# A change to a kernel

A Trainium2 kernel in raw Bass. Each change is traced through the code before it is run; then its result is given, and at the end why.

## The inputs

From the reference program:

~~~python
kernel_name = 'mk_adaln_ffn_d2_seqx_r4_14c0d7'
~~~

The reference program's inputs, by name, type and shape:

~~~text
x: float32 [8, 256, 256]
cond_8: float32 [8, 8]
L0_cond_W_base: float32 [256, 256]
L0_cond_b_base: float32 [256]
L0_cond_As: float32 [8, 16, 256]
L0_cond_Bs: float32 [8, 256, 16]
L0_ffn_ln_g: float32 [256]
L0_ffn_ln_b: float32 [256]
L0_ffn_aw1: float32 [256, 1024]
L0_ffn_ab1: float32 [1024]
L0_ffn_aw2: float32 [1024, 256]
L0_ffn_ab2: float32 [256]
L0_ffn_gate_w: float32 [256, 6]
L0_ffn_gate_b: float32 [6]
L0_ffn_ew1: float32 [6, 256, 512]
L0_ffn_eb1: float32 [6, 512]
L0_ffn_ew2: float32 [6, 512, 256]
L0_ffn_eb2: float32 [6, 256]
L0_ffn_gens: float32 [4, 256, 256]
L0_ffn_gc_w: float32 [512, 1]
L0_ffn_gc_b: float32 [1]
L1_cond_weight: float32 [8, 256, 256]
L1_cond_mask: float32 [256, 256]
L1_cond_bias: float32 [256]
L1_ffn_router_w: float32 [256, 14]
L1_ffn_rms_w: float32 [14, 256]
L1_ffn_w1: float32 [14, 256, 512]
L1_ffn_w2: float32 [14, 512, 256]
L1_ffn_rms_w_s: float32 [2, 256]
L1_ffn_w1_s: float32 [2, 256, 512]
L1_ffn_w2_s: float32 [2, 512, 256]
~~~

## The kernel

This version passes the check below. Parts that the changes do not touch are left out, as marked.

~~~python
import math
from contextlib import ExitStack
import concourse.bass as bass
import numpy as np
from concourse import mybir
F32 = mybir.dt.float32
I32 = mybir.dt.int32
U32 = mybir.dt.uint32
ALU = mybir.AluOpType
ACT = mybir.ActivationFunctionType
AX = mybir.AxisListType
P = 128
B, TOK, D = 8, 256, 256
T = B * TOK
NT = T // P
PER_BATCH = TOK // P
KC = D // P
HID = 512
HC = HID // P
UNIT = KC * HID + HC * D
W2_AT = KC * HID
SLOTS = 16
TOPK = 2
BLK = 512
NBLK = T // BLK
# ... lines 26 to 34 left out
DENSE_BEFORE = (1, 2)
EXPERTS = (6, 14)
DENSE_SLOT = (8, 0)
EXPERT_SLOT = (10, 2)
def routed_tiles(n_experts):
    return (TOPK * T + n_experts * (P - 1)) // P
TILES = tuple(routed_tiles(e) for e in EXPERTS)
# ... lines 42 to 62 left out
for _name, _n in (("ab1", 2 * HC), ("gate_w", KC * EXPERTS[0]),
                  ("router_w", KC * EXPERTS[1]), ("rms", SLOTS * KC)):
# ... lines 65 to 90 left out
class Chain:
    def __init__(self, eng, sem, per):
        self.eng, self.sem, self.per = eng, sem, per
        self.base, self.k = 0, 0
    def start(self, item):
        self.base, self.k = item * self.per, 0
# ... lines 97 to 100 left out
    def wait(self):
        self.eng.wait_ge(self.sem, self.base + self.k)
    def then(self, instruction):
        self.did(instruction)
        self.wait()
def after(eng, sem, step, lag, back, per=1):
# ... lines 107 to 109 left out
def two_layers(nc, x_rows, x_cols, cond, lora, rows, cols, units0, units1, eb1, eb2, gens, gens_t,
               w1c, mask1c, consts, identity2, out):
    ctx = ExitStack()
    with ctx:
# ... lines 114 to 120 left out
        units = sb("units", [P, SLOTS, UNIT])
# ... lines 122 to 126 left out
        scan_on = sb("scan_on", [P, max(EXPERTS), NT])
        row = sb("row", [P, NROWS])
        col = sb("col", [P, NCOLS])
        crep = sb("crep", [P, B])
        c2 = sb("c2", [P, B])
        ring = sb("ring", [P, 4096])
        half = sb("half", [P, 1])
        abel_dot = sb("abel_dot", [P, NT])
        logits = sb("logits", [P, NT, 16])
        top = sb("top", [P, NT, 8])
        top_i = sb("top_i", [P, NT, 8], U32)
        gate_w8 = sb("gate_w8", [P, TOPK, NT])
        pos_i = sb("pos_i", [P, TOPK, NT], I32)
        table = sb("table", [P, 2, max(TILES)], I32)
        small = sb("small", [P, 32])
        small_i = sb("small_i", [P, 12], I32)
        row_sum = sb("row_sum", [P, 2])
        neg_mean = sb("neg_mean", [P, 2])
        sq_sum = sb("sq_sum", [P, 2])
        var = sb("var", [P, 2])
        rstd = sb("rstd", [P, 2])
        inv = sb("inv", [P, NT])
        rot_dot = sb("rot_dot", [P, 2])
        gate = sb("gate", [P, 2])
        def cn(name):
            at, n = CONSTS[name]
            return con[:, at:at + n]
        ident, upper, ones, lane_mask, iota_e, iota_t = (
            cn(n) for n in ("ident", "upper", "ones", "lanes", "iota_e", "iota_t"))
        def r(name):
            at, n = ROWS[name]
            return row[:, at:at + n]
        def cl(name):
            at, n = COLS[name]
            return col[:, at:at + n]
        ab1 = cl("ab1")
# ... lines 163 to 169 stand in the diff
        v, at = cut(at, 2 * D)
        c_row = v.rearrange("p (s d) -> p s d", s=2)
        v, at = cut(at, 2 * D)
        g_row = v.rearrange("p (s d) -> p s d", s=2)
        v, at = cut(at, 2 * D)
        x_t = v.rearrange("p (s k t) -> p s k t", s=2, k=KC)
        v, at = cut(at, 2 * D)
        m_col = v.rearrange("p (s k t) -> p s k t", s=2, k=KC)
        v, at = cut(at, 2 * D)
        less = v.rearrange("p (s d) -> p s d", s=2)
        v, at = cut(at, 2 * D)
        act_junk, dve_junk = v[:, 0:D], v[:, D:2 * D]
        assert at + D <= 4096
        zeros = ring[:, 4096 - D:4096]
        hid_col = ring[:, :].rearrange("p (c t) -> p c t", c=2 * HC)
        at = 0
        q_row = z_all[:, NT - 2:NT, :]
        v, at = cut(at, 2 * D)
        q_col = v.rearrange("p (s k t) -> p s k t", s=2, k=KC)
        v, at = cut(at, 2 * HID)
        q_hidc = v.rearrange("p (s c t) -> p s c t", s=2, c=HC)
        v, at = cut(at, 2 * D)
        q_out = v.rearrange("p (s d) -> p s d", s=2)
        v, at = cut(at, 2 * W2_AT)
        q_w1 = v.rearrange("p (s n) -> p s n", s=2)
        assert at <= 4096
        flat = units[:, :, :].rearrange("p s n -> p (s n)")
        def mats(slot):
            return units[:, slot, :].rearrange("p (g k c) -> p g k c", g=GENS, k=KC)
        A_, AT_, A2_, TR_, PU_, V_ = (mats(s) for s in range(6))
        weff = units[:, 6:8, :].rearrange("p s n -> p (s n)").rearrange("p (b k o) -> p b k o", b=B, k=KC)
        eb1_col = sb("eb1_col", [P, EXPERTS[0] * HC])
        eb2_sb = z_all[:, 0:EXPERTS[0], :].rearrange("p e d -> p (e d)")
        wbot = units[:, 14:16, :].rearrange("p s n -> p (s n)").rearrange("p (b k o) -> p b k o", b=B, k=KC)
        cond_w = [weff, wbot]
        abel = units[:, 6:8, :].rearrange("p s n -> p (s n)").rearrange("p (t d) -> p t d", t=NT)
# ... lines 206 to 221 left out
        for l, (slot, at) in enumerate(((7, EXPERTS[0] * HID - UNIT), (15, 0))):
# ... lines 223 to 238 left out
        s_unit1 = [sem(f"unit1_{i}_loaded") for i in range(SLOTS)]
# ... lines 240 to 268 left out
        s_rms = sem("unit_scaled")
        class Layer:
            pass
        L = []
        for l in range(2):
# ... lines 274 to 293 left out
            y.w1 = sem(f"first_weights_copied{l}")
# ... lines 295 to 334 left out
        EARLY = EXPERTS[0]
        UNITS1_FIRST = (12, 13)
        UNITS1_EARLY = (0, 1, 2, 3, 4, 5)
        UNITS1_LATE = (6, 7, 10, 11, 14, 15)
# ... lines 339 to 345 left out
        def _(sp):
# ... lines 347 to 385 left out
            def routed(l):
                y = L[l]
                all_scattered(sp, y)
                def step(st):
                    if st.has(0):
                        s, t = st.slot(0), st.tile(0)
                        after(sp, y.qt, st, 0, 2)
                        sp.dma_start(q_row[:, s, :], queue[l][bass.ds(t * P, P), :]).then_inc(y.qload[s], 16)
                    if l == 0 and st.i is None and 2 <= st.k < 2 + NWCHUNK:
                        load_masked(st.k - 2)
                    if st.has(STORE_LAG):
                        s, t = st.slot(STORE_LAG), st.tile(STORE_LAG)
                        sp.wait_ge(y.oc, t + 1)
                        sp.dma_start(answer[l][bass.ds(t * P, P), :], q_out[:, s, :]).then_inc(y.ostore[s], 16)
# ... lines 400 to 402 left out
            for s in UNITS1_FIRST:
                sp.dma_start(units[:, s, :], units1[s]).then_inc(s_unit1[s], 16)
# ... lines 405 to 415 left out
            for s in UNITS1_EARLY:
                sp.dma_start(units[:, s, :], units1[s]).then_inc(s_unit1[s], 16)
# ... lines 418 to 421 left out
            for s in (8, 9):
                sp.dma_start(units[:, s, :], units1[s]).then_inc(s_unit1[s], 16)
# ... lines 424 to 426 left out
            for s in UNITS1_LATE:
                if s == SLOTS - 1:
                    sp.wait_ge(L[1].route, ROUTE_STEPS[1])
                sp.dma_start(units[:, s, :], units1[s]).then_inc(s_unit1[s], 16)
            routed(1)
            out_v = out.rearrange("(n p) d -> n p d", p=P)
            def store(st):
                if st.has(0):
# ... lines 435 to 439 left out
                    sp.dma_start(out_v[bass.ds(t, 1), :, :].rearrange("a p d -> (a p) d"),
                                 res[:, bass.ds(t, 1), :].rearrange("p a d -> p (a d)")).then_inc(s_out[s], 16)
# ... lines 442 to 445 left out
        def _(pool):
            nc.gpsimd.memset(half[:, :], -0.5).then_inc(s_zero, 1)
            pool.wait_ge(s_zero, 2)
            def entry(l):
                y, q = L[l], ENTRY_LAG[l]
                powers = Chain(pool, y.pow, POW_STEPS[l])
                def step(st):
# ... lines 453 to 458 left out
                    powers.then(nc.gpsimd.tensor_scalar(var[:, s:s + 1], sq_sum[:, s:s + 1], 1.0 / D,
                                                        (1e-5, 1.1920929e-07)[l], ALU.mult, ALU.add))
                    powers.did(nc.gpsimd.tensor_tensor(rstd[:, s:s + 1], var[:, s:s + 1], half[:, :], ALU.pow))
                    if l == 1:
                        powers.wait()
                        powers.did(nc.gpsimd.tensor_tensor(inv[:, t:t + 1], var[:, s:s + 1], rstd[:, s:s + 1], ALU.mult))
                    if l == 0:
                        pool.wait_ge(s_x[t // GROUP], 16)
                        nc.gpsimd.tensor_tensor(res[:, t, :], c_row[:, s, :], res[:, t, :], ALU.add).then_inc(s_res, 1)
# ... lines 468 to 471 left out
            def scatter(l):
# ... lines 473 to 476 left out
                for t in range(NT):
                    for k in range(TOPK):
                        nc.gpsimd.indirect_dma_start(
                            queue[l], bass.IndirectOffsetOnAxis(pos_i[:, k, t:t + 1].bitcast(U32), 0),
                            z_all[:, t, :], None).then_inc(y.scat[t >= EARLY], 16)
            def mask_weights():
                pool.wait_ge(s_rc, 2)
                nc.gpsimd.tensor_tensor(kron.rearrange("p (b t) -> p b t", t=LANES),
                                        lane_mask.unsqueeze(1).broadcast_to([P, B, LANES]),
                                        crep[:, :].unsqueeze(2).broadcast_to([P, B, LANES]), ALU.mult).then_inc(s_kron, 1)
                pool.wait_ge(s_wc, 32 * NWCHUNK)
                for q in range(NWCHUNK):
                    nc.gpsimd.tensor_tensor(wch[q], wch[q], mch[q], ALU.mult).then_inc(s_wmul, 1)
            def gather(l):
# ... lines 491 to 497 left out
                for t in range(NT):
                    for k in range(TOPK):
                        to = z_all[:, t, :] if k == 0 else second[:, t, :]
                        nc.gpsimd.indirect_dma_start(
                            to, None, answer[l],
                            bass.IndirectOffsetOnAxis(pos_i[:, k, t:t + 1].bitcast(U32), 0)).then_inc(y.gather[t // GROUP], 16)
# ... lines 504 to 512 left out
        def _(act):
# ... lines 514 to 563 left out
            def route_exp(l):
# ... lines 565 to 568 left out
                if l == 1:
                    e = scratch[l][:, 1, 0:NT * EXPERTS[1]]
                    nc.scalar.activation(e, e, ACT.Exp).then_inc(y.expd, 1)
            def ranks(l):
                y = L[l]
                act.wait_ge(y.rank, 2)
                for a, bank in ((4, 1), (5, 0)):
                    n = NT * EXPERTS[l]
                    nc.scalar.copy(scratch[l][:, a, 0:n], ps[bank][:, 0:n]).then_inc(y.ranked, 1)
            def exponentials():
# ... lines 579 to 585 left out
                turns = act.value_load(small_i[0:1, 1:2], min_val=1, max_val=100)
# ... lines 587 to 611 left out
            def dense(l, blocks, after_routed, between=None):
                y = L[l]
                if l == 0 and not after_routed:
                    act.wait_ge(y.norm, NT)
                    act.wait_ge(s_res, NT)
                if after_routed:
                    for s in range(2):
                        act.wait_ge(y.ostore[s], 16 * ((TILES[l] + 1 - s) // 2))
                def one(i):
                    for c in range(2 * HC):
                        if between and c == RANK_AT[l]:
                            between(l)
                        act.wait_ge(y.dh, 2 * HC * i + c + 1)
                        if l == 0 and not after_routed and c == 2 * HC - 1:
                            act.wait_ge(s_qzero[0], 16)
                        if l == 0:
                            nc.scalar.activation(hid_col[:, c, :], ps[HID_BANKS[l][c % 4]][:, :], ACT.Gelu,
                                                 bias=ab1[:, c:c + 1]).then_inc(y.da, 1)
                        else:
                            nc.scalar.activation(hid_col[:, c, :], ps[HID_BANKS[l][c % 4]][:, :], ACT.Silu).then_inc(y.da, 1)
                        if l == 0 and not after_routed and c >= GENS:
                            scale(A_, 7, c - GENS)
                    if between and RANK_AT[l] == 2 * HC:
                        between(l)
                if len(blocks) == 1:
                    one(blocks[0])
                else:
                    with act.Fori(blocks[0], blocks[-1] + 1) as i:
                        one(i)
# ... lines 641 to 643 left out
            dense(0, range(DENSE_BEFORE[0]), False, ranks)
            exponentials()
            routed(0)
            dense(0, range(DENSE_BEFORE[0], NBLK), True)
            entry(1)
            route_exp(1)
            dense(1, [0], False, ranks)
            dense(1, range(1, DENSE_BEFORE[1]), False)
            routed(1)
            dense(1, range(DENSE_BEFORE[1], NBLK), True)
        @block.vector
        def _(dve):
            V = nc.vector
            def prepare():
# ... lines 658 to 663 left out
                V.tensor_scalar(c2[:, :], crep[:, :], 2.0, None, ALU.mult).then_inc(s_prep, 1)
                dve.wait_ge(s_prep, 4)
                for b in range(B):
                    V.tensor_scalar(bsw[:, b, :], bsT, c2[:, b:b + 1], None, ALU.mult).then_inc(s_bsw, 1)
                for b in range(B):
                    dve.wait_ge(s_weffmm, b + 1)
                    V.tensor_tensor(weff[:, b, :, :].rearrange("p k o -> p (k o)"), ps[b % 4][:, :], wbaseT,
                                    ALU.add).then_inc(s_weff, 1)
# ... lines 672 to 674 left out
            def entry(l):
                y, q = L[l], ENTRY_LAG[l]
                stat = Chain(dve, y.stat, ROW_STEPS[l])
                E = EXPERTS[l]
                def step(st):
                    if st.has(q + 2):
# ... lines 681 to 683 left out
                        if l == 0:
                            V.scalar_tensor_tensor(z_all[:, t, :], g_row[:, s, :], rstd[:, s:s + 1], r("ln_b"),
                                                   ALU.mult, ALU.add).then_inc(y.norm, 1)
                        else:
                            V.tensor_scalar(z_all[:, t, :], c_row[:, s, :], rstd[:, s:s + 1], None, ALU.mult
                                            ).then_inc(y.norm, 1)
                    if st.has(q + 4):
                        s, t = st.slot(q + 4), st.tile(q + 4)
                        dve.wait_ge(y.lg, t + 1)
                        if l == 0:
                            V.tensor_tensor(logits[:, t, 0:E], ps[7][:, 0:E], r("gate_b")[:, 0:E], ALU.add).then_inc(y.lgc, 1)
                        else:
                            dve.wait_ge(y.pow, (t + 1) * POW_STEPS[1])
                            V.tensor_scalar(logits[:, t, 0:E], ps[6][:, 0:E], inv[:, t:t + 1], None, ALU.mult).then_inc(y.lgc, 1)
# ... lines 698 to 701 left out
                    if l == 1 and st.has(2):
# ... lines 703 to 705 left out
                        V.scalar_tensor_tensor(res[:, t, :], less[:, s, :], gate[:, s:s + 1], res[:, t, :],
                                               ALU.mult, ALU.add).then_inc(s_x1, 1)
                    if st.has(q):
# ... lines 709 to 713 left out
                        if l == 0:
                            after(dve, s_res, st, q, 2)
                            stat.then(V.scalar_tensor_tensor(c_row[:, s, :], ps[t % 4][:, 0:D], 1.0, r("b_base"),
                                                             ALU.mult, ALU.add, accum_out=row_sum[:, s:s + 1]))
                            stat.then(V.tensor_scalar(neg_mean[:, s:s + 1], row_sum[:, s:s + 1], -1.0 / D, None, ALU.mult))
                            stat.did(V.scalar_tensor_tensor(g_row[:, s, :], c_row[:, s, :], neg_mean[:, s:s + 1], r("ln_g"),
                                                            ALU.add, ALU.mult))
                        else:
                            stat.did(V.tensor_tensor(c_row[:, s, :], ps[3 + s][:, 0:D], r("bias1"), ALU.add))
# ... lines 723 to 729 left out
                    if l == 1 and st.has(1):
# ... lines 731 to 734 left out
                        V.scalar_tensor_tensor(dve_junk, ps[(1, 7)[s]][:, 0:D], 1.0, r("gate_nonabel"),
                                               ALU.mult, ALU.mult, accum_out=rot_dot[:, s:s + 1]).then_inc(s_dot, 1)
# ... lines 737 to 745 left out
            def route(l):
                y, E = L[l], EXPERTS[l]
# ... lines 748 to 770 left out
                ch.then(V.tensor_tensor(both, first, other, ALU.add))
                assert ch.k == BOTH_STEP
                return ch, te, et, both, tot, first, other, cum, e2, den, w_a, w_b
            def queues(l, begun):
                y, E, NQ = L[l], EXPERTS[l], TILES[l]
                ch, te, et, both, tot, first, other, cum, e2, den, w_a, w_b = begun
                dve.wait_ge(y.expd, 1 + l)
                if l == 0:
                    ch.then(V.tensor_scalar(den, e2, 1.0, None, ALU.add))
                    ch.then(V.reciprocal(gate_w8[:, 0, :], den))
                    ch.then(V.tensor_tensor(gate_w8[:, 1, :], e2, gate_w8[:, 0, :], ALU.mult))
                else:
                    ch.then(V.tensor_reduce(den, te(tot), AX.X, ALU.add))
                    ch.then(V.reciprocal(w_a, den))
                    ch.then(V.tensor_tensor(w_b, e2, w_a, ALU.mult))
                    ch.then(V.tensor_tensor(den, w_a, w_b, ALU.add))
                    ch.then(V.tensor_scalar(den, den, 1e-9, None, ALU.add))
                    ch.then(V.reciprocal(e2, den))
                    ch.then(V.tensor_tensor(gate_w8[:, 0, :], w_a, e2, ALU.mult))
                    ch.then(V.tensor_tensor(gate_w8[:, 1, :], w_b, e2, ALU.mult))
                dve.wait_ge(y.ranked, 2)
                in_tile, before = (scratch[l][:, a, 0:NT * E] for a in (4, 5))
                ch.then(V.tensor_copy(et(tot), in_tile.rearrange("p (t e) -> p e t", e=E)))
                ch.then(V.tensor_tensor_scan(cum, scan_on[:, 0:E, :].rearrange("p e t -> p (e t)"), tot, 0.0,
                                             ALU.mult, ALU.add))
                count = et(cum)[:, :, NT - 1:NT].rearrange("p e a -> p (e a)")
                tiles_i, tiles, ends, start = (small_e[:, a, 0:E] for a in range(4))
                tiles_i = tiles_i.bitcast(I32)
                ch.then(V.tensor_scalar(tiles_i, count, float(P - 1), None, ALU.add))
                ch.then(V.tensor_scalar(tiles_i, tiles_i, 7, None, ALU.logical_shift_right))
                ch.then(V.tensor_copy(tiles, tiles_i))
                ch.then(V.tensor_tensor_scan(ends, scan_on[:, 0, 1:2].broadcast_to([P, E]), tiles, 0.0, ALU.mult, ALU.add))
                ch.then(V.tensor_tensor(start, ends, tiles, ALU.subtract))
                ch.then(V.tensor_scalar(start, start, float(P), None, ALU.mult))
                ch.then(V.tensor_tensor(cum, cum, tot, ALU.subtract))
                ch.then(V.tensor_tensor(et(cum), et(cum), start.unsqueeze(2).broadcast_to([P, E, NT]), ALU.add))
                ch.then(V.tensor_tensor(te(tot), te(before), cum.rearrange("p (e t) -> p t e", t=NT), ALU.add))
                for k, v in enumerate((first, other)):
                    ch.then(V.tensor_tensor(te(v), te(v), te(tot), ALU.mult))
                    ch.then(V.tensor_reduce(cum[:, k * NT:(k + 1) * NT], te(v), AX.X, ALU.add))
                    ch.then(V.tensor_copy(pos_i[:, k, :], cum[:, k * NT:(k + 1) * NT]))
                at_or_before = scratch[l][:, 0:3, :].rearrange("p a n -> p (a n)")[:, 0:NQ * E].rearrange("p (q e) -> p q e", e=E)
                ch.then(V.tensor_tensor(at_or_before, iota_t[:, 0:NQ].unsqueeze(2).broadcast_to([P, NQ, E]),
                                        ends.unsqueeze(1).broadcast_to([P, NQ, E]), ALU.is_ge))
                expert = scratch[l][:, 3, 64:64 + NQ]
# ... lines 816 to 822 stand in the diff
                n = GENS // 2
                V.tensor_reduce(small[:, at + half * n * KC:at + (half + 1) * n * KC],
                                v[:, half * n:(half + 1) * n].rearrange("p g k c -> p (g k) c"), AX.X, ALU.add,
                                apply_absolute_value=True).then_inc(s_norm, 1)
            def largest_norms():
                dve.wait_ge(s_norm, 4)
                for power in range(2):
                    at = 4 + power * GENS * KC
                    V.tensor_reduce(small[:, power:power + 1], small[:, at:at + GENS * KC], AX.X, ALU.max).then_inc(s_norm, 1)
            def largest_of_all():
                dve.wait_ge(s_normt, 1)
                V.tensor_reduce(small[0:2, 2:3], ps[5][0:2, 0:P], AX.X, ALU.max).then_inc(s_norm, 1)
                dve.wait_ge(s_norm, NORM_STEPS - 1)
                V.tensor_scalar(small[0:2, 24:26], ident[0:2, 0:2], small[0:2, 2:3], None, ALU.mult).then_inc(s_norm, 1)
            def scaling():
                dve.wait_ge(s_allmax, 1)
                n = Chain(dve, s_norm, 32)
                n.start(0)
                n.k = NORM_STEPS
                e1, e2, t, s1, s2 = (small_i[:, a:a + 1] for a in (4, 5, 0, 2, 3))
                n.then(V.tensor_scalar(small_i[:, 4:6], ps[5][:, 0:2].bitcast(I32), 16, None, ALU.logical_shift_right))
                n.then(V.scalar_tensor_tensor(t, e2, 4.0, e1, ALU.mult, ALU.add))
                n.then(V.tensor_scalar(t, t, LOG_ONE * (9 - 5 * 127) + LOG_SLACK - 1.0, 9.0 * LOG_ONE, ALU.add, ALU.max))
                n.then(V.tensor_scalar(t, t, 60 * 9.0 * LOG_ONE, 57.0, ALU.min, ALU.mult))
                n.then(V.tensor_scalar(small_i[:, 1:2], t, 16, None, ALU.logical_shift_right))
                n.did(V.tensor_scalar(s1, small_i[:, 1:2], -1.0, 127.0, ALU.mult, ALU.add))
                n.then(V.tensor_scalar(s2, small_i[:, 1:2], -2.0, 127.0, ALU.mult, ALU.add))
                n.did(V.tensor_scalar(small_i[:, 7:8], s1, 23, None, ALU.logical_shift_left))
                n.did(V.tensor_scalar(small_i[:, 8:9], s2, 23, None, ALU.logical_shift_left))
                assert n.k == NORM_STEPS + SCALE_STEPS
            def exponentials():
                steps = Chain(dve, s_poly, 64)
                steps.start(0)
                def m(v, g):
                    return v[:, g, :, :].rearrange("p k c -> p (k c)")
                def stt(o, a, c, b):
                    return V.scalar_tensor_tensor(o, a, c, b, ALU.mult, ALU.add)
# ... lines 860 to 862 left out
                    dve.wait_ge(s_scaled, GENS + g + 1)
                    dve.wait_ge(s_id2, 16)
                    steps.did(stt(m(PU_, g), m(A_, g), X1 / X2, m(A2_, g)))
                    steps.then(stt(m(V_, g), m(A_, g), X5 / X6, m(A2_, g)))
                    steps.did(stt(m(V_, g), ident2, X4 / X6, m(V_, g)))
                assert steps.k == POLY_FIRST * GENS
                steps.wait()
                for g in range(GENS):
                    dve.wait_ge(s_prod, GENS + g + 1)
                    steps.did(stt(m(PU_, g), m(A2_, g), X3 / X2, ps[g][:, :]))
                    steps.did(stt(m(V_, g), ps[g][:, :], X7 * X2 / X6, m(V_, g)))
                low = Chain(dve, s_low, 2 * GENS)
                for g in range(GENS):
                    low.did(stt(m(A_, g), m(A2_, g), Y2, m(A_, g)))
                low.wait()
                for g in range(GENS):
                    low.did(V.tensor_tensor(m(A_, g), m(A_, g), ident2, ALU.add))
                low.wait()
                for g in range(GENS):
                    dve.wait_ge(s_prod, 2 * GENS + g + 1)
                    steps.then(stt(m(A_, g), ps[g][:, :], X2 * X6, m(A_, g)))
                turns = dve.value_load(small_i[0:1, 1:2], min_val=1, max_val=100)
                with dve.Fori(0, turns) as i:
                    for g in range(GENS):
                        dve.wait_ge(s_sqp, GENS * i + g + 1)
                        V.tensor_copy(m(A_, g), ps[g][:, :]).then_inc(s_sqc, 1)
                for j in range(2):
                    dve.wait_ge(s_rp, j + 1)
                    V.tensor_copy(m(PU_, j), ps[6 + j][:, :]).then_inc(s_rc, 1)
            def masked_weights():
                for q in range(NWCHUNK):
                    for a in range(2):
                        dve.wait_ge(s_wmm, 2 * q + a + 1)
                        V.tensor_copy(mch[q][:, a * 512:(a + 1) * 512], ps[2 * q + a][:, :]).then_inc(s_wev, 1)
            def routed(l):
                y = L[l]
                top_at = (EXPERT_SLOT[l] + EXPERTS[l] - 1) * UNIT
# ... lines 900 to 911 stand in the diff
                        dve.wait_ge(y.h, t + 1)
                        after(dve, y.o, st, HID_LAG, 2)
                        V.tensor_tensor(q_hidc[:, s, :, :], ps[2 + s][:, :].rearrange("p (c t) -> p c t", c=HC),
                                        eb1_col[:, bass.ds(at, HC)].unsqueeze(2).broadcast_to([P, HC, P]), ALU.add
                                        ).then_inc(y.hb, 1)
                    if l == 1 and st.has(0):
                        s, t = st.slot(0), st.tile(0)
                        dve.wait_ge(y.qt, t + 1)
                        after(dve, y.h, st, 0, 2)
                        V.tensor_copy(q_col[:, s, :, :].rearrange("p k t -> p (k t)"), ps[s][:, 0:D]).then_inc(y.qtc, 1)
                    if st.has(OUT_LAG):
                        s, t = st.slot(OUT_LAG), st.tile(OUT_LAG)
                        if l == 0:
                            at = dve.value_load(table[0:1, 1, bass.ds(t, 1)], min_val=0, max_val=(EXPERTS[0] - 1) * HC)
                        dve.wait_ge(y.o, t + 1)
                        if st.i is not None or st.k - OUT_LAG >= 2:
                            dve.wait_ge(y.ostore[s], 16 * st.turn(OUT_LAG))
                        if l == 0:
                            V.tensor_tensor(q_out[:, s, :], ps[6 + s][:, 0:D], eb2_sb[:, bass.ds(at * (D // HC), D)], ALU.add).then_inc(y.oc, 1)
                        else:
                            V.tensor_copy(q_out[:, s, :], ps[6 + s][:, 0:D]).then_inc(y.oc, 1)
                pipeline(dve, TILES[l], STORE_LAG, step)
            def rotation():
                dve.wait_ge(s_rp, 3)
                V.tensor_copy(rot[:, :, :].rearrange("p k c -> p (k c)"), ps[7][:, :]).then_inc(s_rc, 1)
            def scale_unit(u):
                dve.wait_ge(s_unit1[u], 16)
                for k in range(KC):
                    w = units[:, u, k * HID:(k + 1) * HID]
                    V.tensor_scalar(w, w, rms[:, u, k:k + 1], None, ALU.mult).then_inc(s_rms, 1)
            def add_dense(t):
                dve.wait_ge(L[1].do, t + 1)
                V.tensor_tensor(res[:, t, :], ps[6 + t % 2][:, 0:D], res[:, t, :], ALU.add).then_inc(L[1].doc, 1)
            def mix(t):
                dve.wait_ge(L[0].gather[t // GROUP], 16 * TOPK * GROUP)
                V.tensor_scalar(z_all[:, t, :], z_all[:, t, :], gate_w8[:, 0, t:t + 1], None, ALU.mult).then_inc(s_mixa, 1)
                dve.wait_ge(s_mixa, t + 1)
                V.scalar_tensor_tensor(z_all[:, t, :], second[:, t, :], gate_w8[:, 1, t:t + 1], z_all[:, t, :],
                                       ALU.mult, ALU.add).then_inc(s_mix, 1)
# ... lines 951 to 954 left out
            def add_abel(t):
                y = L[0]
                dabel = Chain(dve, s_dabel, DABEL_STEPS)
                dve.wait_ge(y.do, t + 1)
                V.tensor_tensor(abel[:, t, :], ps[6 + t % 2][:, 0:D], r("ab2"), ALU.add).then_inc(y.doc, 1)
                dve.wait_ge(y.doc, t + 2)
                dabel.start(t)
                dabel.then(V.scalar_tensor_tensor(dense_junk, abel[:, t, :], 1.0, r("gate_abel"),
                                                  ALU.mult, ALU.mult, accum_out=abel_dot[:, t:t + 1]))
                dabel.did(V.tensor_scalar(abel_dot[:, t:t + 1], abel_dot[:, t:t + 1], r("gate_c")[:, 0:1], None, ALU.add))
                dabel.did(V.tensor_tensor(res[:, t, :], abel[:, t, :], res[:, t, :], ALU.add))
            def dense(l, blocks, scaled):
                for i in blocks:
                    for t in range(4 * i, 4 * i + 4):
                        if l == 1:
                            add_dense(t)
                            continue
                        add_abel(t)
                        if i >= NBLK // 2:
                            for m in range(2 * (t - NT // 2), 2 * (t - NT // 2) + 2):
                                mix(m)
                    for u in scaled[i - blocks[0]]:
                        scale_unit(u)
            def final(t, added):
                fin = Chain(dve, s_fin, FINAL_STEPS)
                fin.start(t)
                dve.wait_ge(L[1].gather[t // GROUP], 16 * TOPK * GROUP)
                if added:
                    dve.wait_ge(L[1].doc, t + 2)
                fin.then(V.scalar_tensor_tensor(res[:, t, :], z_all[:, t, :], gate_w8[:, 0, t:t + 1],
                                                res[:, t, :], ALU.mult, ALU.add))
                fin.did(V.scalar_tensor_tensor(res[:, t, :], second[:, t, :], gate_w8[:, 1, t:t + 1],
                                               res[:, t, :], ALU.mult, ALU.add))
            prepare()
            entry(0)
            scaling()
            queues(0, route(0))
            exponentials()
# ... lines 993 to 1003 stand in the diff
            for t in range(NT - GROUP):
                final(t, True)
            for t in range(NT - GROUP, NT):
                final(t, False)
            for t in range(NT - GROUP, NT):
                dve.wait_ge(s_fin, (t + 1) * FINAL_STEPS)
                add_dense(t)
        @block.tensor
        def _(pe):
            mm = nc.tensor.matmul
            def transpose(to, block):
                return nc.tensor.transpose(to, block, ident)
            def keep_awake(n):
                for _ in range(n):
                    mm(ps[4][:, 0:D], zeros[:, 0:P], zeros, start=True, stop=True)
            def layer0_weights():
                pe.wait_ge(s_zero, 2)
                keep_awake(WARM_UP)
                pe.wait_ge(s_cond, 32)
                for b in range(B):
                    pe.wait_ge(s_bsw, b + 1)
                    if b >= 4:
                        pe.wait_ge(s_weff, b - 3)
                    for k in range(KC):
                        i = mm(ps[b % 4][:, k * D:(k + 1) * D], asT[:, k * P:(k + 1) * P], bsw[:, b, :], start=True, stop=True)
                    i.then_inc(s_weffmm, 1)
            def transpose2(bank, rows2, done):
                for k in range(KC):
                    i = transpose(bank[:, k * P:(k + 1) * P], rows2[:, k * P:(k + 1) * P])
                i.then_inc(done, 1)
            def dense_ready(l):
# ... lines 1035 to 1041 stand in the diff
                for k in range(KC):
                    at = k * HID + (c % HC) * P
                    m = mm(ps[HID_BANKS[l][c % 4]][:, :], units[:, u, at:at + P], znt[:, k, bass.ds(i * BLK, BLK)],
                           start=(k == 0), stop=(k == KC - 1))
                m.then_inc(L[l].dh, 1)
            def dense_quarter(l, part):
                half, k = divmod(part, KC)
                at = slice(half * BLK // 2, (half + 1) * BLK // 2)
                m = mm(ps[HID_BANKS[l][0]][:, at], units[:, DENSE_SLOT[l], k * HID:k * HID + P], znt[:, k, at],
                       start=(k == 0), stop=(k == KC - 1))
                if part == 2 * KC - 1:
                    m.then_inc(L[l].dh, 1)
            def entry(l):
                y, q = L[l], ENTRY_LAG[l]
                E = EXPERTS[l]
                def step(st):
                    if st.has(q + 4):
                        t = st.tile(q + 4)
                        pe.wait_ge(y.ztc, t + 1)
                        after(pe, y.lgc, st, q + 4, 1)
                        for k in range(KC):
                            i = mm(ps[(7, 6)[l]][:, 0:E], znt[:, k, t * P:(t + 1) * P], router[l][:, k, :],
                                   start=(k == 0), stop=(k == KC - 1))
                        i.then_inc(y.lg, 1)
                    if st.has(q + 3):
                        t = st.tile(q + 3)
                        pe.wait_ge(y.norm, t + 1)
                        after(pe, y.ztc, st, q + 3, 1)
                        transpose2(ps[(6, 5)[l]], z_all[:, t, :], y.zt)
                    if st.has(q):
                        s, t = st.slot(q), st.tile(q)
                        if l == 0:
                            pe.wait_ge(s_xt[t // GROUP], 16)
                            pe.wait_ge(s_weff, B)
                            after(pe, y.stat, st, q, 4, ROW_STEPS[l])
                            bank = ps[t % 4]
                        else:
# ... lines 1079 to 1126 left out
            def rank(l):
                y, n = L[l], NT * EXPERTS[l]
# ... lines 1129 to 1144 left out
            def exponentials():
# ... lines 1146 to 1156 left out
                for g in range(GENS):
                    pe.wait_ge(s_poly, 3 * GENS + 2 * g + 2)
                    pe.wait_ge(s_trc, GENS + g + 1)
                    product(ps[g], TR_[:, g], V_[:, g]).then_inc(s_prod, 1)
                for g in range(GENS):
                    pe.wait_ge(s_poly, 5 * GENS + g + 1)
                    turned(ps[4 + g], A_[:, g]).then_inc(s_tr, 1)
                turns = pe.value_load(small_i[0:1, 1:2], min_val=1, max_val=100)
                with pe.Fori(0, turns) as i:
                    for g in range(GENS):
                        pe.wait_ge(s_sqtc, GENS * i + g + 1)
                        product(ps[g], AT_[:, g], A_[:, g]).then_inc(s_sqp, 1)
                    for g in range(GENS):
                        pe.wait_ge(s_sqc, GENS * i + g + 1)
                        turned(ps[4 + g], A_[:, g]).then_inc(s_sqt, 1)
                pe.wait_ge(s_sqtc, GENS * turns + GENS)
                product(ps[6], A_[:, 1], AT_[:, 0]).then_inc(s_rp, 1)
                product(ps[7], AT_[:, 2], A_[:, 3]).then_inc(s_rp, 1)
            def masked_weights():
                pe.wait_ge(s_kron, 1)
                pe.wait_ge(L[0].oc, TILES[0])
                product(ps[7], PU_[:, 0], PU_[:, 1]).then_inc(s_rp, 1)
                for q in range(NWCHUNK):
                    pe.wait_ge(s_wmul, q + 1)
                    for a in range(2):
                        if q == NWCHUNK - 1 and a == 1:
                            pe.wait_ge(s_rc, 3)
                        mm(ps[2 * q + a][:, :], kron, wch[q][:, a * 512:(a + 1) * 512], start=True, stop=True
                           ).then_inc(s_wmm, 1)
                pe.wait_ge(s_wev, 2 * NWCHUNK)
            def routed(l):
                y = L[l]
                top_at = (EXPERT_SLOT[l] + EXPERTS[l] - 1) * UNIT
                def unit_of(t):
                    return pe.value_load(table[0:1, 0, bass.ds(t, 1)], min_val=EXPERT_SLOT[l] * UNIT, max_val=top_at)
                def step(st):
# ... lines 1193 to 1199 stand in the diff
                                i = mm(ps[2 + s][:, c * P:(c + 1) * P], q_w1[:, s, k * HID + c * P:k * HID + (c + 1) * P],
                                       q_col[:, s, k, :], start=(k == 0), stop=(k == KC - 1))
                        i.then_inc(y.h, 1)
                    if st.has(0):
                        s, t = st.slot(0), st.tile(0)
                        pe.wait_ge(y.qload[s], 16 * (st.turn(0) + 1))
                        after(pe, y.qtc, st, 0, 2)
                        transpose2(ps[s], q_row[:, s, :], y.qt)
                    if st.has(OUT_LAG):
                        s, t = st.slot(OUT_LAG), st.tile(OUT_LAG)
                        at = unit_of(t)
                        if l == 0 and st.i is None and t == 0:
                            pe.wait_ge(s_rc, 2)
                        pe.wait_ge(y.ha, t + 1)
                        after(pe, y.oc, st, OUT_LAG, 2)
                        for c in range(HC):
                            i = mm(ps[6 + s][:, 0:D], q_hidc[:, s, c, :], flat[:, bass.ds(at + W2_AT + c * D, D)],
                                   start=(c == 0), stop=(c == HC - 1))
                        i.then_inc(y.o, 1)
# ... lines 1219 to 1225 stand in the diff
            def dense(l, blocks, between=None):
                y = L[l]
                if l == 0 and blocks[0] == 0:
                    pe.wait_ge(s_norm, NORM_STEPS + 1)
                pe.wait_ge(y.ztc, NT)
                def one(i, first=0):
                    for c in range(first, 2 * HC):
                        if between and c == RANK_AT[l]:
                            between(l)
                        if c >= 4:
                            pe.wait_ge(y.da, 2 * HC * i + c - 3)
                        dense_chunk(l, i, c)
                    if between and RANK_AT[l] == 2 * HC:
                        between(l)
                    for j in range(4):
                        pe.wait_ge(y.doc, 1 + 4 * i + max(j - 1, 0))
                        for c in range(2 * HC):
                            u = DENSE_SLOT[l] + c // HC
                            if j == 0:
                                pe.wait_ge(y.da, 2 * HC * i + c + 1)
                            at = W2_AT + (c % HC) * D
                            m = mm(ps[6 + j % 2][:, 0:D], hid_col[:, c, j * P:(j + 1) * P], units[:, u, at:at + D],
                                   start=(c == 0), stop=(c == 2 * HC - 1))
                        m.then_inc(y.do, 1)
                if len(blocks) == 1:
                    one(blocks[0], (3, 1)[l] if blocks[0] == 0 else 0)
                else:
                    with pe.Fori(blocks[0], blocks[-1] + 1) as i:
                        one(i)
                pe.wait_ge(y.doc, 1 + 4 * (blocks[-1] + 1))
            layer0_weights()
            pe.wait_ge(s_weff, B)
            pe.wait_ge(s_small, 32)
            entry(0)
            dense(0, range(DENSE_BEFORE[0]), rank)
            exponentials()
            routed(0)
            masked_weights()
            dense(0, range(DENSE_BEFORE[0], NBLK))
            pe.wait_ge(s_wbot, 16 * B)
            entry(1)
            dense(1, [0], rank)
            dense(1, range(1, DENSE_BEFORE[1]))
            routed(1)
            dense(1, range(DENSE_BEFORE[1], NBLK))
# ... lines 1271 to 1276 left out
        at, n = CONSTS[name]
# ... lines 1278 to 1282 left out
def kernel(**inputs):
# ... lines 1284 to 1288 left out
    def unit(w1, w2):
        return np.concatenate([chunks(w1), chunks(w2)], axis=1)
    x = a["x"]
    aw1, aw2 = a["L0_ffn_aw1"], a["L0_ffn_aw2"]
    units0 = [unit(aw1[:, h * HID:(h + 1) * HID], aw2[h * HID:(h + 1) * HID]) for h in range(2)]
    units0 += [unit(a["L0_ffn_ew1"][e], a["L0_ffn_ew2"][e]) for e in range(EXPERTS[0])]
    units1 = [unit(a["L1_ffn_w1_s"][e], a["L1_ffn_w2_s"][e]) for e in range(2)]
    units1 += [unit(a["L1_ffn_w1"][e], a["L1_ffn_w2"][e]) for e in range(EXPERTS[1])]
    rms = np.concatenate([a["L1_ffn_rms_w_s"], a["L1_ffn_rms_w"]])
# ... lines 1298 to 1303 left out
    parts = {"ab1": chunks(a["L0_ffn_ab1"][:, None]), "gate_w": chunks(a["L0_ffn_gate_w"]),
             "router_w": chunks(a["L1_ffn_router_w"]), "rms": rms.reshape(SLOTS, KC, P).transpose(2, 0, 1).reshape(P, -1)}
# ... lines 1306 to 1338 left out
~~~

## The check

Each version is built for the chip and then run in the instruction-level simulator with its race detector on. The run must end, and the outputs must be finite and agree with the reference within bounds. A version can fail by a data race, a semaphore race, a deadlock, NaN or inf, wrong values, a read of memory that it has not written, or a refusal by the build. The simulator fills memory that was never written with NaN and refuses most reads of bytes that still belong to an earlier tile.

## Change 1, to the kernel above

~~~diff
--- before.py
+++ after.py
@@ -163,7 +163,8 @@
         dense_junk = r("ln_g")
         router = [cl("gate_w").rearrange("p (k e) -> p k e", k=KC),
                   cl("router_w").rearrange("p (k e) -> p k e", k=KC)]
-        rms = cl("rms").rearrange("p (s k) -> p s k", k=KC)
+        rms_flat = cl("rms")
+        rms = rms_flat.rearrange("p (s k) -> p s k", k=KC)
         def cut(at, n):
             return ring[:, at:at + n], at + n
         at = 0
@@ -816,7 +817,8 @@
                 ch.then(V.tensor_reduce(expert, at_or_before, AX.X, ALU.add))
                 ch.then(V.tensor_scalar(expert, expert, float(E - 1), None, ALU.min))
                 ch.then(V.tensor_scalar(table[:, 0, 0:NQ], expert, float(UNIT), float(EXPERT_SLOT[l] * UNIT), ALU.mult, ALU.add))
-                ch.then(V.tensor_scalar(table[:, 1, 0:NQ], expert, float(HC), None, ALU.mult))
+                step_of, base = ((HC, 0), (KC, EXPERT_SLOT[1] * KC))[l]
+                ch.then(V.tensor_scalar(table[:, 1, 0:NQ], expert, float(step_of), float(base), ALU.mult, ALU.add))
                 assert ch.k == ROUTE_STEPS[l], ch.k
             def norms(v, half, at, loaded, value):
                 dve.wait_ge(loaded, value)
@@ -900,12 +902,22 @@
                 if l == 0:
                     dve.wait_ge(s_eb, 32)
                     dve.wait_ge(s_units0, 96)
+                else:
+                    for u in range(EXPERT_SLOT[1], SLOTS):
+                        dve.wait_ge(s_unit1[u], 16)
                 def step(st):
                     if st.has(W1_LAG):
                         s, t = st.slot(W1_LAG), st.tile(W1_LAG)
                         at = dve.value_load(table[0:1, 0, bass.ds(t, 1)], min_val=EXPERT_SLOT[l] * UNIT, max_val=top_at)
                         after(dve, y.h, st, W1_LAG, 2)
-                        V.tensor_copy(q_w1[:, s, :], flat[:, bass.ds(at, W2_AT)]).then_inc(y.w1, 1)
+                        if l == 0:
+                            V.tensor_copy(q_w1[:, s, :], flat[:, bass.ds(at, W2_AT)]).then_inc(y.w1, 1)
+                        else:
+                            at_rms = dve.value_load(table[0:1, 1, bass.ds(t, 1)], min_val=EXPERT_SLOT[1] * KC,
+                                                    max_val=(EXPERT_SLOT[1] + EXPERTS[1] - 1) * KC)
+                            for k in range(KC):
+                                V.tensor_scalar(q_w1[:, s, k * HID:(k + 1) * HID], flat[:, bass.ds(at + k * HID, HID)],
+                                                rms_flat[:, bass.ds(at_rms + k, 1)], None, ALU.mult).then_inc(y.w1, 1)
                     if l == 0 and st.has(HID_LAG):
                         s, t = st.slot(HID_LAG), st.tile(HID_LAG)
                         at = dve.value_load(table[0:1, 1, bass.ds(t, 1)], min_val=0, max_val=(EXPERTS[0] - 1) * HC)
@@ -993,11 +1005,11 @@
             routed(0)
             rotation()
             masked_weights()
-            dense(0, range(DENSE_BEFORE[0], NBLK), [UNITS1_FIRST, UNITS1_EARLY[0:2], UNITS1_EARLY[2:6]])
+            dense(0, range(DENSE_BEFORE[0], NBLK), [(), UNITS1_EARLY[0:2], ()])
             entry(1)
             queues(1, route(1))
             dense_begun(1)
-            dense(1, range(DENSE_BEFORE[1]), [(8, 9) + UNITS1_LATE[0:2], UNITS1_LATE[2:]])
+            dense(1, range(DENSE_BEFORE[1]), [(), ()])
             routed(1)
             for i in range(DENSE_BEFORE[1], NBLK - 1):
                 dense(1, [i], [()])
@@ -1035,7 +1047,7 @@
                 if l == 0:
                     pe.wait_ge(s_dense0, 32)
                 else:
-                    pe.wait_ge(s_rms, 2 * KC * 2)
+                    pe.wait_ge(s_rms, 2 * KC)
                 pe.wait_ge(L[l].ztc, GROUP)
             def dense_chunk(l, i, c):
                 u = DENSE_SLOT[l] + c // HC
@@ -1193,7 +1205,7 @@
                     if st.has(HID_LAG):
                         s, t = st.slot(HID_LAG), st.tile(HID_LAG)
                         pe.wait_ge(y.qtc, t + 1)
-                        pe.wait_ge(y.w1, t + 1)
+                        pe.wait_ge(y.w1, (t + 1) * (1, KC)[l])
                         after(pe, y.hb if l == 0 else y.ha, st, HID_LAG, 2)
                         for c in range(HC):
                             for k in range(KC):
@@ -1219,7 +1231,8 @@
                 if l == 0:
                     pe.wait_ge(s_units0, 96)
                 else:
-                    pe.wait_ge(s_rms, SLOTS * KC)
+                    for u in range(EXPERT_SLOT[1], SLOTS):
+                        pe.wait_ge(s_unit1[u], 16)
                     pe.wait_ge(y.ranked, 2)
                 pipeline(pe, TILES[l], STORE_LAG, step)
                 pe.wait_ge(y.oc, TILES[l])
~~~

### Trace

1. The hunks, in order.
- Hunk 1 names the flat view `rms_flat` of `cl("rms")`; `rms` becomes a rearranged view of it. No bytes move.
- Hunk 2: in `queues`, `table[:, 1, 0:NQ]` becomes `expert*step_of + base`, with (HC, 0) for layer 0 and (KC, EXPERT_SLOT[1]*KC) for layer 1.
- Hunk 3: in vector `routed(1)`, waits on `s_unit1[2..15]`. The `q_w1` copy becomes KC `tensor_scalar` multiplies by a run-time column of `rms_flat`, each incrementing `y.w1`.
- Hunk 4: the `scaled` lists shrink to units 0 and 1 only.
- Hunk 5: `dense_ready(1)` waits for `s_rms` at 2*KC instead of 2*KC*2.
- Hunk 6: the PE `y.w1` threshold becomes `(t + 1) * (1, KC)[l]`.
- Hunk 7: the PE wait on `s_rms` at SLOTS*KC becomes waits on `s_unit1[2..15]`.

2. Constants. KC = 2, HC = 4, HID = 512, W2_AT = 1024, UNIT = 1024 + 4*256 = 2048. EXPERTS = (6, 14), and EXPERT_SLOT[1] = 2, so layer 1's experts occupy slots 2 to 15 and its dense weights slots 0 and 1. TILES[1] = (4096 + 14*127)//128 = 5874//128 = 45.

3. Does `rms_flat` index the right scale? The host builds `rms` by concatenating the two shared rows and then the 14 expert rows, followed by `reshape(SLOTS, KC, P).transpose(2, 0, 1).reshape(P, -1)`. Column u*KC + k therefore holds slot u, chunk k. For expert e, slot u = e + 2, and the table gives 2e + 4 = 2(e + 2). Expert 0 gives columns 4 and 5, expert 7 gives 18 and 19, expert 13 gives 30 and 31. The COLS entry is SLOTS*KC = 32 wide. The bounds `min_val=4`, `max_val=(2+13)*2=30` admit every value. The index closes.

4. Does layer 0's table change? `expert*4.0 + 0.0` is the old value, and `max_val=(6-1)*4=20` still holds. The instruction count is unchanged, so `assert ch.k == ROUTE_STEPS[l]` sees the same number. The small integers are exact in fp32 before conversion to I32, as row 0 already relies on for values up to 30720.

5. Is the multiply the same arithmetic? The old `scale_unit` multiplied `units[:, u, k*HID:(k+1)*HID]` by `rms[:, u, k:k+1]` in place, and `q_w1` was a copy. The new one reads `flat[at + k*HID, HID]` and writes `q_w1[:, s, k*HID:(k+1)*HID]`. With at = (2+e)*2048, trip k=0 covers columns 0..511 and k=1 covers 512..1023, all of W2_AT. Each chunk is scaled once, since the expert units are no longer passed to `scale_unit`. The second-layer weights at `at + W2_AT` were never scaled before either.

6. Are units 0 and 1 scaled before PE reads them? `dense(0, range(1, 4), [(), UNITS1_EARLY[0:2], ()])` picks `scaled[i - 1]`; i = 2 gives (0, 1). That makes 2 units * KC = 4 increments of `s_rms`. `dense_ready(1)` waits for 2*KC = 4. The old figure 8 counted units 12 and 13 first; with them gone, 4 means exactly units 0 and 1, both chunks. Their W2 bytes are ordered too, since `scale_unit` waits on `s_unit1[u]` before incrementing. The list lengths, three for three blocks and two for `range(2)`, match.

7. Who orders expert weight reads? Vector waits `s_unit1[u] >= 16` for u = 2..15 before `step` runs, covering reads of `flat` for w1. PE waits for the same set before reading `flat[at + W2_AT + ...]`. Each semaphore receives one load's 16, and the Trainium skill's DMA page says only the full 16 means all data landed. Both readers therefore have the complete load. No in-place writer of these slots remains.

8. Could the new waits deadlock? SP issues slots 12, 13, then 0..5, then 8, 9, then 6, 7, 10, 11, 14, 15, all before its `routed(1)`. Slot 15 waits on `L[1].route >= ROUTE_STEPS[1]`, which Vector reaches in `queues(1, ...)`, ahead of `routed(1)`. The printed waits form no cycle. SP lines 405 to 426 are partly left out; no printed line there waits on `s_rms`. Vector previously waited for these same loads inside `dense(1, range(2))`, an earlier point, so later waits add no dependence.

9. `y.w1` counts. Vector adds 2 per tile: tile 0 ends at 2, tile 22 at 46, tile 44 at 90. PE waits 2, 46 and 90. For layer 0 the factor remains 1. Since the waited count includes both increments, PE sees both halves of slot s.

10. Reuse of `q_w1`. `after(dve, y.h, st, W1_LAG, 2)` precedes both multiplies; with lag two and two slots, tile 2 needs tile 0's `h`. PE's increment sits on the last matmul of that tile, and the TensorE page says matmuls complete in program order. The first writes cover ring bytes that held `hid_col`; Vector has passed `add_dense(7)`, which waits `do` at 8, after PE's last reads in blocks 0 and 1. This remains ahead of `routed(1)` without the scaling calls. The two halves are disjoint, so they need no wait between them.

11. Which waits left with the removed `scale_unit` calls? Only `s_unit1[u]` waits on Vector, restored for 2..15 in step 7 and kept for 0 and 1. Of Vector's other work between those points, `entry(1)` and `queues(1, route(1))`, the latter uses `scratch[1]` in slot 15, whose load SP holds until routing ends. Nothing printed in that stretch needs an expert unit to have been loaded.

12. Is the new operand legal? The scalar is an fp32 [P, 1] SBUF column at a register-held offset. The VectorE page allows a [P, 1] scalar read per partition. The Trainium skill does not say whether its address may come from a register. Run-time starts already appear on tensor operands, such as `eb1_col[:, bass.ds(at, HC)]`. This stays the residual risk; no printed line refuses it. Register use is two value loads per tile against layer 0's three.

13. Is `table` row 1 available in layer 1? It is written before the last `ch.then` wait, and `value_load` on the same engine follows that. The other printed reads of row 1 are guarded by `l == 0`. Closed.

14. Weighing. Indices, counts and orderings all close. The riskiest new access is `rms_flat[:, bass.ds(at_rms + k, 1)]`, kept in range and matched to the slot by `float(step_of), float(base)`; the weight reads are closed by `dve.wait_ge(s_unit1[u], 16)`. The forecast is a pass, with a small chance that the build refuses the run-time scalar pointer.

Verdict before the run: it passes the check (chance of passing: 80 in 100).

### Result

The version passed the check.

## Why change 1 passed

A near version deadlocked:

~~~text
DeadlockException: Deadlock detected!
simulate(): machine quiescent with 17 timeline(s) still parked — deadlock:
  core 0 I-1520: parked on SemWait { wait: SyncWait { sync_type: semaphore, id: 207, ant_name: Some("z_transposed1"), wait_mode: sem_ge_imm, wait_value: Some(15), wait_reg: None }, receive_overhead_ns: 8 }
  core 0 I-242: parked on SemWait { wait: SyncWait { sync_type: semaphore, id: 212, ant_name: Some("route_steps1"), wait_mode: sem_ge_imm, wait_value: Some(36), wait_reg: None }, receive_overhead_ns: 0 }
[cut]
~~~

From that version to this one:

~~~diff
--- before.py
+++ after.py
@@ -1048,5 +1048,5 @@
                     pe.wait_ge(s_dense0, 32)
                 else:
-                    pe.wait_ge(s_rms, 2 * KC * 2)
+                    pe.wait_ge(s_rms, 2 * KC)
                 pe.wait_ge(L[l].ztc, GROUP)
             def dense_chunk(l, i, c):
~~~

The place where it could most easily have broken is the count on `s_rms`. `scale_unit` adds KC = 2 per unit. The old lists scaled all 16 units, 32 increments, which the removed wait at `SLOTS * KC` needed. The new lists `[(), UNITS1_EARLY[0:2], ()]` and `[(), ()]` scale only units 0 and 1, so `s_rms` ends at 4. These are the layer 1 dense units, and `pe.wait_ge(s_rms, 2 * KC)` asks for exactly 4: reachable, and reached only when both are scaled.

The near version differs only there and waits for `2 * KC * 2` = 8. Nothing printed raises `s_rms` past 4, so the PE queue parks in `dense_ready(1)`. The message shows the followers: a wait for `z_transposed1` at 15 and one for `route_steps1` at 36. Likely the PE stops during `entry(1)`, so later transposes and then routing do not come. The call to `dense_ready` and part of PE's own entry are not printed.

The expert units need no count now: Vector scales into `q_w1` while copying, and both Vector and PE wait on `s_unit1[u]` at 16 for slots 2 to 15. The rule, that a wait must not exceed the increments that will come, is from the code and the message.

The trace in hindsight. The forecast was right. Step 6 decided it: two units times KC give 4, the new threshold, while the old 8 counted units 12 and 13 as well. It did not trace what a threshold left at 8 would park.

Step 8 is false in "Vector previously waited for these same loads inside `dense(1, range(2))`". That holds for 8, 9, 6, 7, 10, 11, 14 and 15; units 12, 13 and 2 to 5 were waited for in `dense(0, range(DENSE_BEFORE[0], NBLK), ...)`. The conclusion stands, since both points come before `routed(1)`.

Step 12's doubt, a scalar column at a register-held offset, is settled for the build and simulator; on the chip it is not run. Step 8 rested partly on left-out SP lines.

To carry over. When work that increments a semaphore is moved elsewhere, recount every remaining wait on that semaphore against the increments still issued, and check that the reduced count still stands for the items the waiter reads.
